# Gated cross-attention block with an FP8-rounded gated feed-forward layer

A Trainium2 kernel in raw Bass, and a series of changes to it. Each change is traced through the code, then its result is given.

The setup gathers and quantises the feed-forward weights; a loop over batches then normalises x, splits queries, keys and values into high and low halves, and runs attention and the feed-forward rows. Attention covers four groups of four heads; 13 key tiles per head (`NT`) give 52 units per group (`UNITS`), and one group's maxima over 52 chunks (`CH`) are computed while the previous group's units run. PE forms scores in PSUM banks 0 and 1, ScalarE takes the exponentials into `pr`, Pool or VectorE subtracts the bf16 high part to fill `prl`, and PE multiplies both parts with `vst`. Stacked operands `kst` and `qst` are filled by DMA from the sync engine and alternate by group. Order between the engines is kept by hand-counted semaphores, most of whose thresholds in the batch loop carry a per-batch base.

## The inputs

The reference program's inputs, by name, type and shape:

~~~text
x: float32 [4, 512, 512]
ctx_2048: float32 [4, 1601, 512]
g_xattn: float32 [1]
g_ffn: float32 [1]
L0_ffn_w_gate: float32 [1408, 512]
L0_ffn_w_up: float32 [1408, 512]
L0_ffn_w_down: float32 [512, 1408]
L0_ffn_up_reorder_index: int32 [512]
L0_ffn_down_reorder_index: int32 [1408]
~~~

## The kernel

This version passes the check below.

~~~python
import concourse.bass as bass
from concourse import mybir
from contextlib import ExitStack
def flamingo_gated_block(nc, x_d, ctx_d, gx_d, gf_d, wg_d, wu_d, wd_d, didx_d, out_d):
    nc.disable_value_cache = True
    f32, f16, bf16, i32 = mybir.dt.float32, mybir.dt.float16, mybir.dt.bfloat16, mybir.dt.int32
    ALU = mybir.AluOpType
    ACT = mybir.ActivationFunctionType
    AX = mybir.AxisListType
    B, S, D = x_d.shape
    SK = ctx_d.shape[1]
    I = wg_d.shape[0]
    P = 128
    H = 16
    HD = D // H
    SCALE = HD ** -0.5
    MASKED = -10000.0
    QT = S // P
    NG, GH = 4, 4
    NEAR = SK - S
    NF = 9
    FL = NEAR // NF
    NT = NF + QT
    KT = [(FL * t, FL) for t in range(NF)] + [(NEAR + P * i, P) for i in range(QT)]
    ST = 3 * HD + 1
    IT = I // P
    DC = D // P
    GC = 4
    CW = I // GC
    FP8_MAX = 448.0
    EXP_BITS = 0x7F800000
    MIN_EXP, ROUND = 2.0 ** -6, 1.5 * 2.0 ** 20
    NEG = -1.0e30
    EPS = 1e-5
    VW = 2 * HD + 1
    LAG = 3
    MAX_AT = 14
    UNITS = GH * NT
    CH = 52
    on_dve = [n % 2 == 1 and (n // UNITS == NG - 1 or not MAX_AT <= n % UNITS < MAX_AT + CH // 2)
              for n in range(NG * UNITS)]
    low_at = [sum(on_dve[m] == on_dve[n] for m in range(n + 1)) for n in range(NG * UNITS)]
    DVE_LOW = sum(on_dve)
    POOL_LOW = NG * UNITS - DVE_LOW
    assert NF * FL == NEAR and IT * P == I
    chunks = []
    for hh in range(GH):
        for qt in range(QT):
            end = NEAR + P * (qt + 1)
            for c in range((end + 511) // 512):
                chunks.append((hh, qt, c, 512 * c, min(512 * c + 512, end)))
    assert len(chunks) == CH
    with ExitStack() as ctx:
        def sb(name, shape, dt=f32):
            return ctx.enter_context(nc.sbuf_tensor(name, shape, dt))
        def sem(name):
            return ctx.enter_context(nc.semaphore(name))
        idf = sb("idf", [P, P])
        idh = sb("idh", [P, P], f16)
        idb = sb("idb", [P, P], bf16)
        onesf = sb("onesf", [P, P])
        later = sb("later", [P, P])
        maskT = sb("maskT", [P, P], bf16)
        floor = sb("floor", [P, GH, QT])
        count = sb("count", [P, QT])
        cneg = sb("cneg", [P, 1])
        half = sb("half", [P, QT])
        gates = sb("gates", [1, 2])
        tg = sb("tg", [P, 2])
        idx = sb("idx", [P, IT], i32)
        wgu = sb("wgu", [P, DC, 2 * I], bf16)
        wdn = sb("wdn", [P, IT, D], bf16)
        wsb = sb("wsb", [P, 2 * I])
        wdb = sb("wdb", [P, D])
        xs = sb("xs", [P, QT, D])
        ctxt = sb("ctxt", [P, NT, D])
        vst = sb("vst", [P, NT, H, VW], f16)
        kTh = sb("kTh", [P, NG, SK], f16)
        kTl = sb("kTl", [P, NG, SK], f16)
        qTh = sb("qTh", [P, NG, S], f16)
        qTl = sb("qTl", [P, NG, S], f16)
        kst = [sb(f"kst{i}", [ST, GH, SK], f16) for i in range(2)]
        qst = [sb(f"qst{i}", [ST, GH, S], f16) for i in range(2)]
        suf = sb("suf", [P, QT, D])
        NP, NL = 6, 4
        pr = sb("pr", [P, NP, S])
        prh = pr[:, :, :].bitcast(bf16).rearrange("p n (s two) -> p n s two", two=2)[:, :, :, 1]
        prl = sb("prl", [P, NL, S], f16)
        oT = sb("oT", [VW, S])
        stat = sb("stat", [P, QT, 6])
        mv = sb("mv", [P, QT, 2])
        ve = sb("ve", [P, QT])
        rstd = sb("rstd", [P, QT])
        mch = sb("mch", [P, GH, QT, 4])
        mg = sb("mg", [P, GH, QT])
        m16 = sb("m16", [P, 2, GH, QT], f16)
        mrow = sb("mrow", [GH, 2, S], f16)
        w = sb("w", [P, 2, GH, QT])
        cmb = sb("cmb", [P, 2, QT, HD])
        den = sb("den", [P, 3, QT])
        qtT = prl[:, 0:3, :].bitcast(bf16).rearrange("p a b -> p (a b)")[:, 0:IT * P].rearrange("p (c n) -> p c n", c=IT)
        qxT = sb("qxT", [P, DC, P], bf16)
        sc = sb("sc", [P, 8])
        flat = ctxt[:, :, :].rearrange("p t d -> p (t d)")
        t_g, t_u, t_v, t_m = (flat[:, i * I:(i + 1) * I] for i in range(4))
        t_q = flat[:, 4 * I:4 * I + I // 2].bitcast(bf16)
        wring = [flat[:, i * D:(i + 1) * D] for i in range(2)]
        wdt = t_u[:, 0:I]
        diag = flat[:, 4 * I + I // 2:4 * I + I // 2 + P]
        ps = ctx.enter_context(nc.psum_tensor("ps", [P, 8, 512], f32))
        def bank16(n, dt):
            return ps[:, n, :].bitcast(dt)
        consts, gin, idx_in = sem("consts"), sem("gin"), sem("idx_in")
        gate_mm, gate_th = sem("gate_mm"), sem("gate_th")
        wrow_in = [sem("wrow_in0"), sem("wrow_in1")]
        wdn_in, wq_ready, wT_mm, wT_sb, wrow_used = (sem(n) for n in ("wdn_in", "wq_ready", "wT_mm", "wT_sb", "wrow_used"))
        dve_s = sem("dve_s")
        x_in, ctx_in = sem("x_in"), sem("ctx_in")
        var_ready, rstd_ready = sem("var_ready"), sem("rstd_ready")
        xl_ready, tp_mm, hi_done, lo_done = sem("xl_ready"), sem("tp_mm"), sem("hi_done"), sem("lo_done")
        vh_done, low_pool, low_dve = sem("vh_done"), sem("low_pool"), sem("low_dve")
        vst_done, suf_mm, suf_done = sem("vst_done"), sem("suf_mm"), sem("suf_done")
        stk = [sem("stk0"), sem("stk1")]
        mx_mm, mx_red, m_ready, mT_mm, mrow_ready = (sem(n) for n in ("mx_mm", "mx_red", "m_ready", "mT_mm", "mrow_ready"))
        mrow_in = [sem("mrow_in0"), sem("mrow_in1")]
        w_done, qk_mm, ex_done, pv_done = sem("w_done"), sem("qk_mm"), sem("ex_done"), sem("pv_done")
        o_ev, o_tr, o_done = sem("o_ev"), sem("o_tr"), sem("o_done")
        qx_ready, qxT_mm, qxT_sb = sem("qx_ready"), sem("qxT_mm"), sem("qxT_sb")
        gu_mm, g_sc, th_done, gu_used = sem("gu_mm"), sem("g_sc"), sem("th_done"), sem("gu_used")
        qt_ready, qtT_mm, qtT_sb, dn_mm = sem("qt_ready"), sem("qtT_mm"), sem("qtT_sb"), sem("dn_mm")
        y_done, out_st = sem("y_done"), sem("out_st")
        NTP = QT + NT
        STK = 6 * GH * 16
        XT = QT * 16
        NJ = 2 * IT + DC
        block = ctx.enter_context(nc.Block())
        def put_shift(sp, b, g):
            sp.wait_ge(mrow_ready, b * NG + g + 1)
            for hh in range(GH):
                sp.dma_start(qst[g % 2][ST - 1:ST, hh, :], mrow[hh:hh + 1, g % 2, :]).then_inc(mrow_in[g % 2], 16)
        def put_stacks(sp, b, g):
            if g >= 2:
                sp.wait_ge(pv_done, b * NG * UNITS + (g - 1) * UNITS)
            for part, (kp, qp) in enumerate(((kTh, qTh), (kTl, qTh), (kTh, qTl))):
                to = slice(HD * part, HD * part + HD)
                for r in range(GH):
                    rows = slice(HD * r, HD * r + HD)
                    sp.dma_start(kst[g % 2][to, r, :], kp[rows, g, :]).then_inc(stk[g % 2], 16)
                    sp.dma_start(qst[g % 2][to, r, :], qp[rows, g, :]).then_inc(stk[g % 2], 16)
        @block.sync
        def _(sp):
            sp.dma_start(idx[:, :], didx_d.rearrange("(p t) -> p t", t=IT)).then_inc(idx_in, 16)
            sp.dma_start(gates[0:1, 0:1], gx_d.rearrange("(a n) -> a n", a=1)).then_inc(gin, 16)
            sp.dma_start(gates[0:1, 1:2], gf_d.rearrange("(a n) -> a n", a=1)).then_inc(gin, 16)
            for o in range(DC):
                sp.wait_ge(wrow_used, 2 * IT + o)
                sp.dma_start(wdt, wd_d[o * P:(o + 1) * P, :]).then_inc(wdn_in, 16)
            sp.wait_ge(wT_sb, NJ)
            with sp.Fori(0, B) as b:
                sp.dma_start(xs[:, :, :], x_d[b].rearrange("(t p) d -> p t d", p=P)).then_inc(x_in, 16)
                sp.dma_start(ctxt[0:FL, 0:NF, :], ctx_d[b, 0:NEAR, :].rearrange("(t p) d -> p t d", p=FL)).then_inc(ctx_in, 16)
                sp.dma_start(ctxt[:, NF:NT, :], ctx_d[b, NEAR:SK, :].rearrange("(t p) d -> p t d", p=P)).then_inc(ctx_in, 16)
                sp.wait_ge(hi_done, b * NTP + NTP)
                sp.wait_ge(lo_done, b * NTP + NTP)
                put_stacks(sp, b, 0)
                put_stacks(sp, b, 1)
                put_shift(sp, b, 0)
                put_shift(sp, b, 1)
                for g in range(2, NG):
                    put_stacks(sp, b, g)
                    put_shift(sp, b, g)
                for qt in range(QT):
                    sp.wait_ge(y_done, b * QT + qt + 1)
                    sp.dma_start(out_d[b, qt * P:(qt + 1) * P, :], xs[:, qt, :]).then_inc(out_st, 16)
                sp.wait_ge(out_st, b * XT + XT)
                sp.nop(nofuse=True)
        @block.gpsimd
        def _(pool):
            nc.gpsimd.memset(idf[:, :], 0.0).then_inc(consts, 1)
            pool.wait_ge(consts, 1)
            nc.gpsimd.memset(onesf[:, :], 1.0).then_inc(consts, 1)
            pool.wait_ge(consts, 2)
            nc.gpsimd.memset(maskT[:, :], 0.0).then_inc(consts, 1)
            pool.wait_ge(consts, 3)
            nc.gpsimd.memset(floor[:, :, :], MASKED / SCALE).then_inc(consts, 1)
            pool.wait_ge(consts, 4)
            nc.gpsimd.memset(cneg[:, :], MASKED).then_inc(consts, 1)
            pool.wait_ge(consts, 5)
            nc.gpsimd.memset(half[:, :], -0.5).then_inc(consts, 1)
            pool.wait_ge(consts, 6)
            nc.gpsimd.memset(vst[:, :, :, 2 * HD:VW], 1.0).then_inc(consts, 1)
            pool.wait_ge(consts, 7)
            nc.gpsimd.memset(kst[0][ST - 1:ST, :, :], 1.0).then_inc(consts, 1)
            pool.wait_ge(consts, 8)
            nc.gpsimd.memset(kst[1][ST - 1:ST, :, :], 1.0).then_inc(consts, 1)
            pool.wait_ge(consts, 9)
            nc.gpsimd.memset(mch[:, :, :, :], -3.0e38).then_inc(consts, 1)
            pool.wait_ge(consts, 10)
            nc.gpsimd.iota(count[:, :], [[-P, QT]], base=S - 1, channel_multiplier=-1,
                           allow_small_or_imprecise_dtypes=True).then_inc(consts, 1)
            pool.wait_ge(consts, 11)
            nc.gpsimd.affine_select(out=idf[:, :], in_=idf[:, :], compare_op=ALU.not_equal, fill=1.0, base=0,
                                    pattern=[[-1, P]], channel_multiplier=1).then_inc(consts, 1)
            pool.wait_ge(consts, 12)
            nc.gpsimd.affine_select(out=maskT[:, :], in_=maskT[:, :], compare_op=ALU.is_ge, fill=NEG, base=0,
                                    pattern=[[1, P]], channel_multiplier=-1).then_inc(consts, 1)
            pool.wait_ge(consts, 13)
            nc.gpsimd.affine_select(out=later[:, :], in_=onesf[:, :], compare_op=ALU.is_gt, fill=0.0, base=0,
                                    pattern=[[-1, P]], channel_multiplier=1).then_inc(consts, 1)
            pool.wait_ge(consts, 14)
            nc.gpsimd.affine_select(out=floor[:, :, :], in_=floor[:, :, :], compare_op=ALU.is_gt, fill=-3.0e38,
                                    base=S - 1, pattern=[[0, GH], [-P, QT]], channel_multiplier=-1).then_inc(consts, 1)
            pool.wait_ge(consts, 15)
            nc.gpsimd.tensor_copy(idh[:, :], idf[:, :]).then_inc(consts, 1)
            pool.wait_ge(consts, 16)
            nc.gpsimd.tensor_copy(idb[:, :], idf[:, :]).then_inc(consts, 1)
            pool.wait_ge(consts, 17)
            pool.wait_ge(idx_in, 16)
            for j in range(2 * IT):
                if j >= 2:
                    pool.wait_ge(wrow_used, j - 1)
                nc.gpsimd.indirect_dma_start(
                    out=wring[j % 2], out_offset=None, in_=(wg_d if j % 2 == 0 else wu_d)[:, :],
                    in_offset=bass.IndirectOffsetOnAxis(ap=idx[:, j // 2:j // 2 + 1], axis=0)).then_inc(wrow_in[j % 2], 16)
            with pool.Fori(0, B) as b:
                pool.wait_ge(var_ready, 2 * b + 1)
                nc.gpsimd.tensor_tensor(rstd[:, :], ve[:, :], half[:, :], ALU.pow).then_inc(rstd_ready, 1)
                for t, (k0, kn) in enumerate(KT):
                    pool.wait_ge(vh_done, b * NT + t + 1)
                    nc.gpsimd.tensor_tensor(vst[0:kn, t, :, HD:2 * HD],
                                            ctxt[0:kn, t, :].rearrange("p (h d) -> p h d", h=H),
                                            vst[0:kn, t, :, 0:HD], ALU.subtract).then_inc(vst_done, 1)
                for n in range(NG * UNITS):
                    if on_dve[n]:
                        continue
                    t = n % NT
                    q0 = max(0, t - NF) * P
                    kn = KT[t][1]
                    if n >= NL:
                        pool.wait_ge(pv_done, b * NG * UNITS + n - NL + 1)
                    pool.wait_ge(ex_done, b * NG * UNITS + n + 1)
                    nc.gpsimd.tensor_tensor(prl[0:kn, n % NL, q0:S], pr[0:kn, n % NP, q0:S], prh[0:kn, n % NP, q0:S],
                                            ALU.subtract).then_inc(low_pool, 1)
                pool.wait_ge(var_ready, 2 * b + 2)
                nc.gpsimd.tensor_tensor(rstd[:, :], ve[:, :], half[:, :], ALU.pow).then_inc(rstd_ready, 1)
        def act_shift(act, b, g):
            act.wait_ge(m_ready, b * NG + g + 1)
            nc.scalar.activation(w[:, g % 2, :, :], m16[:, g % 2, :, :], ACT.Exp, bias=cneg[:, 0:1],
                                 scale=SCALE).then_inc(w_done, 1)
            act.wait_ge(mT_mm, b * NG + g + 1)
            if g >= 2:
                act.wait_ge(mrow_in[g % 2], b * 2 * GH * 16 + (g // 2) * GH * 16)
            nc.scalar.copy(mrow[:, g % 2, :], bank16(7, f16)[0:GH, 0:S]).then_inc(mrow_ready, 1)
        def act_out(act, b, h):
            act.wait_ge(pv_done, b * NG * UNITS + (h + 1) * NT)
            if h >= 1:
                act.wait_ge(o_tr, b * H + h)
            nc.scalar.copy(oT[:, :], ps[0:VW, 2 + h % 2, :]).then_inc(o_ev, 1)
        @block.scalar
        def _(act):
            act.wait_ge(consts, 17)
            act.wait_ge(gate_mm, 1)
            nc.scalar.activation(tg[:, :], ps[:, 3, 0:2], ACT.Tanh).then_inc(gate_th, 1)
            for j in range(NJ):
                act.wait_ge(wT_mm, j + 1)
                if j < 2 * IT:
                    t, c0 = j // 2, (j % 2) * I
                    nc.scalar.copy(wgu[:, :, c0 + t * P:c0 + (t + 1) * P],
                                   bank16(6, bf16)[:, 0:D].rearrange("p (c n) -> p c n", c=DC))
                    nc.scalar.copy(wsb[:, c0 + t * P:c0 + (t + 1) * P], ps[:, 4, 0:P]).then_inc(wT_sb, 1)
                else:
                    o = j - 2 * IT
                    nc.scalar.copy(wdn[:, 0:8, o * P:(o + 1) * P],
                                   bank16(6, bf16).rearrange("p (c n) -> p c n", c=8))
                    nc.scalar.copy(wdn[:, 8:IT, o * P:(o + 1) * P],
                                   bank16(7, bf16)[:, 0:(IT - 8) * P].rearrange("p (c n) -> p c n", n=P))
                    nc.scalar.copy(wdb[:, o * P:(o + 1) * P], ps[:, 4, 0:P]).then_inc(wT_sb, 1)
            with act.Fori(0, B) as b:
                for i in range(NTP):
                    act.wait_ge(tp_mm, b * NTP + i + 1)
                    src = ps[:, 6 + i % 2, :].rearrange("p (g n) -> p g n", g=NG)
                    if i < QT:
                        nc.scalar.copy(qTh[:, :, i * P:(i + 1) * P], src).then_inc(hi_done, 1)
                    else:
                        k0, kn = KT[i - QT]
                        nc.scalar.copy(kTh[:, :, k0:k0 + kn], src[:, :, 0:kn]).then_inc(hi_done, 1)
                for t, (k0, kn) in enumerate(KT):
                    nc.scalar.copy(vst[0:kn, t, :, 0:HD],
                                   ctxt[0:kn, t, :].rearrange("p (h d) -> p h d", h=H)).then_inc(vh_done, 1)
                for qt in range(QT):
                    act.wait_ge(suf_mm, b * QT + qt + 1)
                    nc.scalar.copy(suf[:, qt, :], ps[:, 2 + qt % 2, :]).then_inc(suf_done, 1)
                act_shift(act, b, 0)
                for g in range(NG):
                    for u in range(UNITS):
                        hh, t = divmod(u, NT)
                        q0 = max(0, t - NF) * P
                        kn = KT[t][1]
                        n = g * UNITS + u
                        act.wait_ge(qk_mm, b * NG * UNITS + n + 1)
                        if n >= NP:
                            act.wait_ge(pv_done, b * NG * UNITS + n - NP + 1)
                        nc.scalar.activation(pr[0:kn, n % NP, q0:S], ps[0:kn, n % 2, q0:S], ACT.Exp,
                                             scale=SCALE).then_inc(ex_done, 1)
                        if u == MAX_AT + CH // 2 + 2 and g + 1 < NG:
                            act_shift(act, b, g + 1)
                        if t == LAG and n >= NT:
                            act_out(act, b, g * GH + hh - 1)
                act_out(act, b, H - 1)
                for qt in range(QT):
                    act.wait_ge(qxT_mm, b * QT + qt + 1)
                    nc.scalar.copy(qxT[:, :, :], bank16(6, bf16)[:, 0:D].rearrange("p (c n) -> p c n", c=DC)).then_inc(qxT_sb, 1)
                    for c in range(GC):
                        n = qt * GC + c
                        act.wait_ge(g_sc, b * QT * GC + n + 1)
                        nc.scalar.activation(t_v[:, c * CW:(c + 1) * CW], t_g[:, c * CW:(c + 1) * CW], ACT.Tanh,
                                             scale=0.5).then_inc(th_done, 1)
                    act.wait_ge(qtT_mm, b * QT + qt + 1)
                    nc.scalar.copy(qtT[:, 0:8, :], bank16(6, bf16).rearrange("p (c n) -> p c n", c=8))
                    nc.scalar.copy(qtT[:, 8:IT, :],
                                   bank16(7, bf16)[:, 0:(IT - 8) * P].rearrange("p (c n) -> p c n", n=P)).then_inc(qtT_sb, 1)
        def max_chunk(pe, b, g, j):
            hh, qt, c, k0, k1 = chunks[j]
            n = g * CH + j
            if j == 0:
                pe.wait_ge(stk[g % 2], b * 2 * STK + (g // 2 + 1) * STK)
            if n >= 2:
                pe.wait_ge(mx_red, b * NG * CH + n - 1)
            bank = 4 + n % 2
            d0 = NEAR + P * qt
            lo, hi = max(k0, d0), min(k1, d0 + P)
            last = nc.tensor.matmul(ps[:, bank, 0:k1 - k0], qst[g % 2][0:ST - 1, hh, qt * P:(qt + 1) * P],
                                    kst[g % 2][0:ST - 1, hh, k0:k1], start=True, stop=(hi <= lo))
            if hi > lo:
                last = nc.tensor.matmul(ps[:, bank, lo - k0:hi - k0], maskT[:, :], idb[:, lo - d0:hi - d0],
                                        start=False, stop=True)
            last.then_inc(mx_mm, 1)
        def shift_rows(pe, b, g):
            pe.wait_ge(m_ready, b * NG + g + 1)
            for qt in range(QT):
                last = nc.tensor.transpose(bank16(7, f16)[0:GH, qt * P:(qt + 1) * P], m16[:, g % 2, :, qt], idh[:, :])
            last.then_inc(mT_mm, 1)
        def score_unit(pe, b, g, u):
            hh, t = divmod(u, NT)
            k0, kn = KT[t]
            n = g * UNITS + u
            q0 = max(0, t - NF) * P
            if n >= 2:
                pe.wait_ge(ex_done, b * NG * UNITS + n - 1)
            last = nc.tensor.matmul(ps[0:kn, n % 2, q0:S], kst[g % 2][:, hh, k0:k0 + kn], qst[g % 2][:, hh, q0:S],
                                    start=True, stop=(t < NF))
            if t >= NF:
                last = nc.tensor.matmul(ps[:, n % 2, q0:q0 + P], idb[:, :], maskT[:, :], start=False, stop=True)
            last.then_inc(qk_mm, 1)
        def value_unit(pe, b, g, u):
            hh, t = divmod(u, NT)
            kn = KT[t][1]
            n = g * UNITS + u
            h = g * GH + hh
            q0 = max(0, t - NF) * P
            if t == 0 and h >= 2:
                pe.wait_ge(o_ev, b * H + h - 1)
            if on_dve[n]:
                pe.wait_ge(low_dve, b * DVE_LOW + low_at[n])
            else:
                pe.wait_ge(low_pool, b * POOL_LOW + low_at[n])
            for part, exps in enumerate((prh[0:kn, n % NP, q0:S], prl[0:kn, n % NL, q0:S])):
                last = nc.tensor.matmul(ps[0:VW, 2 + h % 2, q0:S], vst[0:kn, t, h, :], exps,
                                        start=(t == 0 and part == 0), stop=(t == NT - 1 and part == 1))
            last.then_inc(pv_done, 1)
        def turn_out(pe, b, h):
            pe.wait_ge(o_ev, b * H + h + 1)
            if h >= 1:
                pe.wait_ge(o_done, b * H + h)
            pe.nop(nofuse=True)
            for qt in range(QT):
                last = nc.tensor.transpose(ps[:, 6, qt * VW:(qt + 1) * VW],
                                           oT[:, qt * P:(qt + 1) * P], idf[0:VW, 0:VW])
            last.then_inc(o_tr, 1)
        def ffn_tile(pe, b, qt):
            pe.wait_ge(qx_ready, b * QT + qt + 1)
            for c in range(DC):
                last = nc.tensor.transpose(bank16(6, bf16)[:, c * P:(c + 1) * P], t_q[:, c * P:(c + 1) * P], idb[:, :])
            last.then_inc(qxT_mm, 1)
            pe.wait_ge(qxT_sb, b * QT + qt + 1)
            for c in range(GC):
                n = qt * GC + c
                if n >= 2:
                    pe.wait_ge(gu_used, b * QT * GC + n - 1)
                for side in range(2):
                    for k in range(DC):
                        last = nc.tensor.matmul(ps[:, 2 * (n % 2) + side, 0:CW], qxT[:, k, :],
                                                wgu[:, k, side * I + c * CW:side * I + (c + 1) * CW],
                                                start=(k == 0), stop=(k == DC - 1))
                last.then_inc(gu_mm, 1)
            pe.wait_ge(qt_ready, b * QT + qt + 1)
            for c in range(IT):
                last = nc.tensor.transpose(bank16(6 + c // 8, bf16)[:, (c % 8) * P:(c % 8 + 1) * P],
                                           t_q[:, c * P:(c + 1) * P], idb[:, :])
            last.then_inc(qtT_mm, 1)
            pe.wait_ge(qtT_sb, b * QT + qt + 1)
            if qt >= 1:
                pe.wait_ge(y_done, b * QT + qt)
            for c in range(IT):
                last = nc.tensor.matmul(ps[:, 4, :], qtT[:, c, :], wdn[:, c, :], start=(c == 0), stop=(c == IT - 1))
            last.then_inc(dn_mm, 1)
        @block.tensor
        def _(pe):
            pe.wait_ge(consts, 17)
            pe.wait_ge(gin, 32)
            nc.tensor.matmul(ps[:, 3, 0:2], onesf[0:1, :], gates[0:1, :], start=True, stop=True).then_inc(gate_mm, 1)
            for j in range(NJ):
                pe.wait_ge(wq_ready, j + 1)
                if j >= 1:
                    pe.wait_ge(wT_sb, j)
                quant = (t_q[:, 0:D].rearrange("p (c n) -> p c n", c=DC) if j < 2 * IT
                         else t_q.rearrange("p (n c) -> p c n", c=IT))
                for c in range(DC if j < 2 * IT else IT):
                    nc.tensor.transpose(bank16(6 + c // 8, bf16)[:, (c % 8) * P:(c % 8 + 1) * P],
                                        quant[:, c, :], idb[:, :])
                nc.tensor.matmul(ps[:, 4, 0:P], onesf[:, :], diag, start=True, stop=True).then_inc(wT_mm, 1)
            with pe.Fori(0, B) as b:
                for i in range(NTP):
                    if i < QT:
                        pe.wait_ge(xl_ready, b * QT + i + 1)
                        src, kn = pr[:, i % 2, :], P
                    else:
                        if i == QT:
                            pe.wait_ge(ctx_in, b * 32 + 32)
                        kn = KT[i - QT][1]
                        src = ctxt[0:kn, i - QT, :]
                    if i >= 2:
                        pe.wait_ge(lo_done, b * NTP + i - 1)
                    for g in range(NG):
                        last = nc.tensor.transpose(ps[:, 6 + i % 2, g * P:g * P + kn], src[:, g * P:(g + 1) * P],
                                                   idf[0:kn, 0:kn])
                    last.then_inc(tp_mm, 1)
                for qt in range(QT):
                    if qt >= 2:
                        pe.wait_ge(suf_done, b * QT + qt - 1)
                    for i in range(qt, QT):
                        last = nc.tensor.matmul(ps[:, 2 + qt % 2, :], (later if i == qt else onesf)[:, :],
                                                ctxt[:, NF + i, :], start=(i == qt), stop=(i == QT - 1))
                    last.then_inc(suf_mm, 1)
                pe.wait_ge(suf_done, b * QT + QT)
                pe.wait_ge(vst_done, b * NT + NT)
                for j in range(CH):
                    max_chunk(pe, b, 0, j)
                shift_rows(pe, b, 0)
                for g in range(NG):
                    pe.wait_ge(mrow_in[g % 2], b * 2 * GH * 16 + (g // 2 + 1) * GH * 16)
                    for u in range(UNITS + LAG):
                        if u < UNITS:
                            score_unit(pe, b, g, u)
                            if g + 1 < NG and 0 <= u - MAX_AT < CH // 2:
                                max_chunk(pe, b, g + 1, 2 * (u - MAX_AT))
                                max_chunk(pe, b, g + 1, 2 * (u - MAX_AT) + 1)
                            if g + 1 < NG and u == MAX_AT + CH // 2 + 2:
                                shift_rows(pe, b, g + 1)
                        if u >= LAG:
                            value_unit(pe, b, g, u - LAG)
                        if u < UNITS and u % NT == LAG + 3 and g * GH + u // NT >= 1:
                            turn_out(pe, b, g * GH + u // NT - 1)
                turn_out(pe, b, H - 1)
                for qt in range(QT):
                    ffn_tile(pe, b, qt)
        class Steps:
            def __init__(self, dve, base):
                self.dve, self.base, self.n = dve, base, 0
            def step(self, ins):
                ins.then_inc(dve_s, 1)
                self.n += 1
                return ins
            def settle(self):
                self.dve.wait_ge(dve_s, self.base + self.n)
        def round_fp8(s, out, v, m):
            s.settle()
            s.step(nc.vector.tensor_scalar(m.bitcast(i32), v.bitcast(i32), EXP_BITS, None, ALU.bitwise_and))
            s.settle()
            s.step(nc.vector.tensor_scalar(m, m, MIN_EXP, ROUND, ALU.max, ALU.mult))
            s.settle()
            s.step(nc.vector.tensor_tensor(v, v, m, ALU.add))
            s.settle()
            return nc.vector.tensor_tensor(out, v, m, ALU.subtract)
        BATCH_STEPS = 2 * 2 * QT + 2 * NG + 8 * H + 20 * QT
        def norm_stats(dve, s, b, which):
            for qt in range(QT):
                s.step(nc.vector.bn_stats(stat[:, qt, :], xs[:, qt, :]))
            s.settle()
            dve.nop(nofuse=True)
            for qt in range(QT):
                s.step(nc.vector.bn_aggr(mv[:, qt, :], stat[:, qt, :]))
            s.settle()
            nc.vector.tensor_scalar(ve[:, :], mv[:, :, 1], EPS, None, ALU.add).then_inc(var_ready, 1)
            dve.wait_ge(rstd_ready, 2 * b + which + 1)
        def max_reduce(dve, s, b, g, j):
            hh, qt, c, k0, k1 = chunks[j]
            n = g * CH + j
            dve.wait_ge(mx_mm, b * NG * CH + n + 1)
            nc.vector.tensor_reduce(mch[:, hh, qt, c:c + 1], ps[:, 4 + n % 2, 0:k1 - k0], AX.X, ALU.max).then_inc(mx_red, 1)
        def low_part(dve, b, n):
            t = n % NT
            q0, kn = max(0, t - NF) * P, KT[t][1]
            if n >= NL:
                dve.wait_ge(pv_done, b * NG * UNITS + n - NL + 1)
            dve.wait_ge(ex_done, b * NG * UNITS + n + 1)
            nc.vector.tensor_tensor(prl[0:kn, n % NL, q0:S], pr[0:kn, n % NP, q0:S], prh[0:kn, n % NP, q0:S],
                                    ALU.subtract).then_inc(low_dve, 1)
        def max_finish(dve, s, b, g):
            dve.wait_ge(mx_red, b * NG * CH + (g + 1) * CH)
            if g >= 1:
                dve.wait_ge(m_ready, b * NG + g)
            s.step(nc.vector.tensor_reduce(mg[:, :, :], mch[:, :, :, :], AX.X, ALU.max))
            s.settle()
            s.step(nc.vector.tensor_tensor(mg[:, :, :], mg[:, :, :], floor[:, :, :], ALU.max))
            s.settle()
            nc.vector.tensor_scalar(m16[:, g % 2, :, :], mg[:, :, :], -1.0, None, ALU.mult).then_inc(m_ready, 1)
        def join_out(dve, s, b, h):
            g, hh = divmod(h, GH)
            cols = slice(h * HD, (h + 1) * HD)
            ww = w[:, g % 2, hh, :]
            got = ps[:, 6, 0:QT * VW].rearrange("p (t d) -> p t d", t=QT)
            wide = [P, QT, HD]
            dve.wait_ge(w_done, b * NG + g + 1)
            s.settle()
            s.step(nc.vector.tensor_tensor(den[:, 0, :], ww, count[:, :], ALU.mult))
            s.step(nc.vector.tensor_tensor(cmb[:, 0, :, :], suf[:, :, cols], ww.unsqueeze(2).broadcast_to(wide), ALU.mult))
            dve.wait_ge(o_tr, b * H + h + 1)
            s.settle()
            s.step(nc.vector.tensor_tensor(den[:, 1, :], den[:, 0, :], got[:, :, 2 * HD], ALU.add))
            s.step(nc.vector.tensor_tensor(cmb[:, 1, :, :], cmb[:, 0, :, :], got[:, :, 0:HD], ALU.add))
            s.settle()
            nc.vector.tensor_tensor(cmb[:, 1, :, :], cmb[:, 1, :, :], got[:, :, HD:2 * HD], ALU.add).then_inc(o_done, 1)
            s.settle()
            s.step(nc.vector.reciprocal(den[:, 2, :], den[:, 1, :]))
            s.settle()
            s.step(nc.vector.tensor_scalar(den[:, 0, :], den[:, 2, :], tg[:, 0:1], None, ALU.mult))
            s.settle()
            dve.wait_ge(o_done, b * H + h + 1)
            s.step(nc.vector.tensor_tensor(cmb[:, 0, :, :], cmb[:, 1, :, :],
                                           den[:, 0, :].unsqueeze(2).broadcast_to(wide), ALU.mult))
            s.settle()
            s.step(nc.vector.tensor_tensor(xs[:, :, cols], xs[:, :, cols], cmb[:, 0, :, :], ALU.add))
        def ffn_rows(dve, s, b, qt):
            xc, v = pr[:, 0, :], pr[:, 1, :]
            if qt >= 1:
                dve.wait_ge(y_done, b * QT + qt)
            s.step(nc.vector.tensor_scalar(xc, xs[:, qt, :], mv[:, qt, 0:1], rstd[:, qt:qt + 1], ALU.subtract, ALU.mult))
            s.settle()
            s.step(nc.vector.tensor_reduce(sc[:, 0:1], xc, AX.X, ALU.max, apply_absolute_value=True))
            s.settle()
            s.step(nc.vector.tensor_scalar(sc[:, 1:2], sc[:, 0:1], 1.0 / FP8_MAX, None, ALU.mult))
            s.settle()
            s.step(nc.vector.reciprocal(sc[:, 2:3], sc[:, 1:2]))
            s.step(nc.vector.tensor_scalar(sc[:, 3:4], sc[:, 1:2], 0.5, None, ALU.mult))
            s.settle()
            s.step(nc.vector.tensor_scalar(v, xc, sc[:, 2:3], None, ALU.mult))
            round_fp8(s, t_q[:, 0:D], v, t_m[:, 0:D]).then_inc(qx_ready, 1)
            for c in range(GC):
                n = qt * GC + c
                cols = slice(c * CW, (c + 1) * CW)
                dve.wait_ge(gu_mm, b * QT * GC + n + 1)
                nc.vector.scalar_tensor_tensor(t_g[:, cols], ps[:, 2 * (n % 2), 0:CW], sc[:, 1:2], wsb[:, cols],
                                               ALU.mult, ALU.mult).then_inc(g_sc, 1)
                nc.vector.scalar_tensor_tensor(t_u[:, cols], ps[:, 2 * (n % 2) + 1, 0:CW], sc[:, 3:4],
                                               wsb[:, I + c * CW:I + (c + 1) * CW], ALU.mult, ALU.mult).then_inc(gu_used, 1)
            dve.wait_ge(th_done, b * QT * GC + (qt + 1) * GC)
            dve.wait_ge(g_sc, b * QT * GC + (qt + 1) * GC)
            s.step(nc.vector.scalar_tensor_tensor(t_v, t_v, 1.0, t_g, ALU.add, ALU.mult))
            dve.wait_ge(gu_used, b * QT * GC + (qt + 1) * GC)
            s.settle()
            s.step(nc.vector.tensor_tensor(t_v, t_v, t_u, ALU.mult))
            s.settle()
            s.step(nc.vector.tensor_reduce(sc[:, 4:5], t_v, AX.X, ALU.max, apply_absolute_value=True))
            s.settle()
            s.step(nc.vector.tensor_scalar(sc[:, 5:6], sc[:, 4:5], 1.0 / FP8_MAX, None, ALU.mult))
            s.settle()
            s.step(nc.vector.reciprocal(sc[:, 6:7], sc[:, 5:6]))
            s.step(nc.vector.tensor_scalar(sc[:, 7:8], sc[:, 5:6], tg[:, 1:2], None, ALU.mult))
            s.settle()
            s.step(nc.vector.tensor_scalar(t_v, t_v, sc[:, 6:7], None, ALU.mult))
            round_fp8(s, t_q, t_v, t_m).then_inc(qt_ready, 1)
            dve.wait_ge(dn_mm, b * QT + qt + 1)
            s.step(nc.vector.scalar_tensor_tensor(t_m[:, 0:D], ps[:, 4, :], sc[:, 7:8], wdb[:, :], ALU.mult, ALU.mult))
            s.settle()
            nc.vector.tensor_tensor(xs[:, qt, :], xs[:, qt, :], t_m[:, 0:D], ALU.add).then_inc(y_done, 1)
        @block.vector
        def _(dve):
            dve.wait_ge(consts, 17)
            s = Steps(dve, 0)
            for j in range(NJ):
                if j < 2 * IT:
                    dve.wait_ge(wrow_in[j % 2], 16 * (j // 2 + 1))
                    rows, n = wring[j % 2], D
                else:
                    dve.wait_ge(wdn_in, 16 * (j - 2 * IT + 1))
                    rows, n = wdt, I
                if j >= 1:
                    dve.wait_ge(wT_mm, j)
                v, m = t_v[:, 0:n], t_m[:, 0:n]
                s.step(nc.vector.tensor_reduce(sc[:, 0:1], rows, AX.X, ALU.max, apply_absolute_value=True))
                s.settle()
                s.step(nc.vector.tensor_scalar(sc[:, 1:2], sc[:, 0:1], 1.0 / FP8_MAX, None, ALU.mult))
                s.settle()
                s.step(nc.vector.reciprocal(sc[:, 2:3], sc[:, 1:2]))
                s.settle()
                s.step(nc.vector.tensor_scalar(diag, idf[:, :], sc[:, 1:2], None, ALU.mult))
                nc.vector.tensor_scalar(v, rows, sc[:, 2:3], None, ALU.mult).then_inc(wrow_used, 1)
                dve.wait_ge(wrow_used, j + 1)
                round_fp8(s, t_q[:, 0:n], v, m).then_inc(wq_ready, 1)
            setup = s.n
            with dve.Fori(0, B) as b:
                s = Steps(dve, b * BATCH_STEPS + setup)
                dve.wait_ge(x_in, b * 16 + 16)
                norm_stats(dve, s, b, 0)
                for qt in range(QT):
                    if qt >= 2:
                        dve.wait_ge(tp_mm, b * NTP + qt - 1)
                    nc.vector.tensor_scalar(pr[:, qt % 2, :], xs[:, qt, :], mv[:, qt, 0:1], rstd[:, qt:qt + 1],
                                            ALU.subtract, ALU.mult).then_inc(xl_ready, 1)
                for i in range(NTP):
                    dve.wait_ge(hi_done, b * NTP + i + 1)
                    src = ps[:, 6 + i % 2, :].rearrange("p (g n) -> p g n", g=NG)
                    if i < QT:
                        hi, lo, kn = qTh[:, :, i * P:(i + 1) * P], qTl[:, :, i * P:(i + 1) * P], P
                    else:
                        k0, kn = KT[i - QT]
                        hi, lo = kTh[:, :, k0:k0 + kn], kTl[:, :, k0:k0 + kn]
                    nc.vector.tensor_tensor(lo, src[:, :, 0:kn], hi, ALU.subtract).then_inc(lo_done, 1)
                for j in range(CH):
                    max_reduce(dve, s, b, 0, j)
                max_finish(dve, s, b, 0)
                dve.wait_ge(suf_done, b * QT + QT)
                dve.wait_ge(gate_th, 1)
                for g in range(NG):
                    for u in range(UNITS + 1):
                        if g + 1 < NG and 0 <= u - MAX_AT < CH // 2:
                            max_reduce(dve, s, b, g + 1, 2 * (u - MAX_AT))
                            max_reduce(dve, s, b, g + 1, 2 * (u - MAX_AT) + 1)
                        if g + 1 < NG and u == MAX_AT + CH // 2:
                            max_finish(dve, s, b, g + 1)
                        if u >= 1 and on_dve[g * UNITS + u - 1]:
                            low_part(dve, b, g * UNITS + u - 1)
                        if u < UNITS and u % NT == LAG + 4 and g * GH + u // NT >= 1:
                            join_out(dve, s, b, g * GH + u // NT - 1)
                join_out(dve, s, b, H - 1)
                s.settle()
                norm_stats(dve, s, b, 1)
                for qt in range(QT):
                    ffn_rows(dve, s, b, qt)
                assert s.n == BATCH_STEPS, s.n
_INS = ['x', 'ctx_2048', 'g_xattn', 'g_ffn', 'L0_ffn_w_gate', 'L0_ffn_w_up', 'L0_ffn_w_down', 'L0_ffn_down_reorder_index']
def kernel(**inputs):
    import numpy as np
    import concourse.bacc as bacc
    from concourse import mybir as mb
    from concourse.bass_utils import run_bass_kernel_spmd as run
    nc = bacc.Bacc("TRN2", target_bir_lowering=False, num_devices=1)
    arrays, args = {}, []
    for name in _INS:
        a = np.ascontiguousarray(inputs[name])
        arrays[f"in_{name}"] = a
        args.append(nc.dram_tensor(f"in_{name}", a.shape, mb.dt.from_np(a.dtype), kind="ExternalInput").ap())
    out = nc.dram_tensor("out_0", inputs['x'].shape, mb.dt.float32, kind="ExternalOutput").ap()
    flamingo_gated_block(nc, *args, out)
    r = run(nc, [arrays], core_ids=[0])
    return r.results[0]["out_0"]
~~~

## The check

Each version is built for the chip and then run in the instruction-level simulator with its race detector on. The run must end, and the outputs must be finite and agree with the reference within bounds. A version can fail by a data race (a PSUM bank conflict among them), a semaphore race, a deadlock, NaN or inf, wrong values, a read of memory that it has not written, or a refusal by the build. The simulator fills memory that was never written with NaN and refuses most reads of bytes that still belong to an earlier tile.

## Change 1, to the kernel above

~~~diff
--- before.py
+++ after.py
@@ -37,8 +37,7 @@
     MAX_AT = 14
     UNITS = GH * NT
     CH = 52
-    on_dve = [n % 2 == 1 and (n // UNITS == NG - 1 or not MAX_AT <= n % UNITS < MAX_AT + CH // 2)
-              for n in range(NG * UNITS)]
+    on_dve = [n % 4 == 1 for n in range(NG * UNITS)]
     low_at = [sum(on_dve[m] == on_dve[n] for m in range(n + 1)) for n in range(NG * UNITS)]
     DVE_LOW = sum(on_dve)
     POOL_LOW = NG * UNITS - DVE_LOW
@@ -633,7 +632,7 @@
                 dve.wait_ge(suf_done, b * QT + QT)
                 dve.wait_ge(gate_th, 1)
                 for g in range(NG):
-                    for u in range(UNITS + 1):
+                    for u in range(UNITS):
                         if g + 1 < NG and 0 <= u - MAX_AT < CH // 2:
                             max_reduce(dve, s, b, g + 1, 2 * (u - MAX_AT))
                             max_reduce(dve, s, b, g + 1, 2 * (u - MAX_AT) + 1)
@@ -641,7 +640,7 @@
                             max_finish(dve, s, b, g + 1)
                         if u >= 1 and on_dve[g * UNITS + u - 1]:
                             low_part(dve, b, g * UNITS + u - 1)
-                        if u < UNITS and u % NT == LAG + 4 and g * GH + u // NT >= 1:
+                        if u % NT == LAG + 4 and g * GH + u // NT >= 1:
                             join_out(dve, s, b, g * GH + u // NT - 1)
                 join_out(dve, s, b, H - 1)
                 s.settle()
~~~

The change gives VectorE every fourth low-part unit through a new `on_dve` rule, and shortens the VectorE unit loop to `range(UNITS)`, dropping the `u < UNITS` test. Two things are to be checked: whether every unit marked in `on_dve` still gets its `low_part` call within its group, and whether `low_part` calls among the `max_reduce` calls leave no cycle of waits through `low_dve`, `pv_done` and `mx_red`.

`UNITS` is 52, a multiple of 4, so `n % 4 == 1` marks u = 1, 5, ..., 49 in every group: 13 units. `low_part` for unit u - 1 is issued at iteration u, so unit 49 is served at iteration 50, and `range(UNITS)` runs to 51. Iteration 52 would serve only unit 51, and 51 % 4 is 3, so that unit is Pool's. The dropped test is always true in the shorter range. Every marked unit gets its call inside its group.

At iteration u (14 to 39, in the first three groups) VectorE reduces chunks 2(u - 14) and 2(u - 14) + 1, then calls `low_part` for unit u - 1. PE at iteration u issues score u, those two chunks, then `value_unit` of u - 3. The chunks need `mx_red` from VectorE iteration u - 1; the value needs `low_dve` from iteration u - 2 or Pool. `low_part` needs exp u - 1, whose score PE issued at iteration u - 1, and `pv_done` through unit u - 5, from PE iteration u - 2. The reductions need the chunks of PE's own iteration u, which PE issues ahead of its value; each other wait named here leads back to an earlier iteration, so no circle closes.

Verdict: it passes the check.

Result: the version passed the check.

## Change 2, on top of change 1

~~~diff
--- before.py
+++ after.py
@@ -33,14 +33,10 @@
     NEG = -1.0e30
     EPS = 1e-5
     VW = 2 * HD + 1
-    LAG = 3
+    LAG = 2
     MAX_AT = 14
     UNITS = GH * NT
     CH = 52
-    on_dve = [n % 4 == 1 for n in range(NG * UNITS)]
-    low_at = [sum(on_dve[m] == on_dve[n] for m in range(n + 1)) for n in range(NG * UNITS)]
-    DVE_LOW = sum(on_dve)
-    POOL_LOW = NG * UNITS - DVE_LOW
     assert NF * FL == NEAR and IT * P == I
     chunks = []
     for hh in range(GH):
@@ -81,11 +77,12 @@
         kst = [sb(f"kst{i}", [ST, GH, SK], f16) for i in range(2)]
         qst = [sb(f"qst{i}", [ST, GH, S], f16) for i in range(2)]
         suf = sb("suf", [P, QT, D])
-        NP, NL = 6, 4
+        NP, NL = 4, 3
         pr = sb("pr", [P, NP, S])
         prh = pr[:, :, :].bitcast(bf16).rearrange("p n (s two) -> p n s two", two=2)[:, :, :, 1]
         prl = sb("prl", [P, NL, S], f16)
         oT = sb("oT", [VW, S])
+        xl = sb("xl", [P, 2, D])
         stat = sb("stat", [P, QT, 6])
         mv = sb("mv", [P, QT, 2])
         ve = sb("ve", [P, QT])
@@ -97,7 +94,7 @@
         w = sb("w", [P, 2, GH, QT])
         cmb = sb("cmb", [P, 2, QT, HD])
         den = sb("den", [P, 3, QT])
-        qtT = prl[:, 0:3, :].bitcast(bf16).rearrange("p a b -> p (a b)")[:, 0:IT * P].rearrange("p (c n) -> p c n", c=IT)
+        qtT = sb("qtT", [P, IT, P], bf16)
         qxT = sb("qxT", [P, DC, P], bf16)
         sc = sb("sc", [P, 8])
         flat = ctxt[:, :, :].rearrange("p t d -> p (t d)")
@@ -117,7 +114,7 @@
         x_in, ctx_in = sem("x_in"), sem("ctx_in")
         var_ready, rstd_ready = sem("var_ready"), sem("rstd_ready")
         xl_ready, tp_mm, hi_done, lo_done = sem("xl_ready"), sem("tp_mm"), sem("hi_done"), sem("lo_done")
-        vh_done, low_pool, low_dve = sem("vh_done"), sem("low_pool"), sem("low_dve")
+        vh_done, pl_done = sem("vh_done"), sem("pl_done")
         vst_done, suf_mm, suf_done = sem("vst_done"), sem("suf_mm"), sem("suf_done")
         stk = [sem("stk0"), sem("stk1")]
         mx_mm, mx_red, m_ready, mT_mm, mrow_ready = (sem(n) for n in ("mx_mm", "mx_red", "m_ready", "mT_mm", "mrow_ready"))
@@ -230,8 +227,6 @@
                                             ctxt[0:kn, t, :].rearrange("p (h d) -> p h d", h=H),
                                             vst[0:kn, t, :, 0:HD], ALU.subtract).then_inc(vst_done, 1)
                 for n in range(NG * UNITS):
-                    if on_dve[n]:
-                        continue
                     t = n % NT
                     q0 = max(0, t - NF) * P
                     kn = KT[t][1]
@@ -239,7 +234,7 @@
                         pool.wait_ge(pv_done, b * NG * UNITS + n - NL + 1)
                     pool.wait_ge(ex_done, b * NG * UNITS + n + 1)
                     nc.gpsimd.tensor_tensor(prl[0:kn, n % NL, q0:S], pr[0:kn, n % NP, q0:S], prh[0:kn, n % NP, q0:S],
-                                            ALU.subtract).then_inc(low_pool, 1)
+                                            ALU.subtract).then_inc(pl_done, 1)
                 pool.wait_ge(var_ready, 2 * b + 2)
                 nc.gpsimd.tensor_tensor(rstd[:, :], ve[:, :], half[:, :], ALU.pow).then_inc(rstd_ready, 1)
         def act_shift(act, b, g):
@@ -359,10 +354,7 @@
             q0 = max(0, t - NF) * P
             if t == 0 and h >= 2:
                 pe.wait_ge(o_ev, b * H + h - 1)
-            if on_dve[n]:
-                pe.wait_ge(low_dve, b * DVE_LOW + low_at[n])
-            else:
-                pe.wait_ge(low_pool, b * POOL_LOW + low_at[n])
+            pe.wait_ge(pl_done, b * NG * UNITS + n + 1)
             for part, exps in enumerate((prh[0:kn, n % NP, q0:S], prl[0:kn, n % NL, q0:S])):
                 last = nc.tensor.matmul(ps[0:VW, 2 + h % 2, q0:S], vst[0:kn, t, h, :], exps,
                                         start=(t == 0 and part == 0), stop=(t == NT - 1 and part == 1))
@@ -422,7 +414,7 @@
                 for i in range(NTP):
                     if i < QT:
                         pe.wait_ge(xl_ready, b * QT + i + 1)
-                        src, kn = pr[:, i % 2, :], P
+                        src, kn = xl[:, i % 2, :], P
                     else:
                         if i == QT:
                             pe.wait_ge(ctx_in, b * 32 + 32)
@@ -497,14 +489,6 @@
             n = g * CH + j
             dve.wait_ge(mx_mm, b * NG * CH + n + 1)
             nc.vector.tensor_reduce(mch[:, hh, qt, c:c + 1], ps[:, 4 + n % 2, 0:k1 - k0], AX.X, ALU.max).then_inc(mx_red, 1)
-        def low_part(dve, b, n):
-            t = n % NT
-            q0, kn = max(0, t - NF) * P, KT[t][1]
-            if n >= NL:
-                dve.wait_ge(pv_done, b * NG * UNITS + n - NL + 1)
-            dve.wait_ge(ex_done, b * NG * UNITS + n + 1)
-            nc.vector.tensor_tensor(prl[0:kn, n % NL, q0:S], pr[0:kn, n % NP, q0:S], prh[0:kn, n % NP, q0:S],
-                                    ALU.subtract).then_inc(low_dve, 1)
         def max_finish(dve, s, b, g):
             dve.wait_ge(mx_red, b * NG * CH + (g + 1) * CH)
             if g >= 1:
@@ -541,7 +525,7 @@
             s.settle()
             s.step(nc.vector.tensor_tensor(xs[:, :, cols], xs[:, :, cols], cmb[:, 0, :, :], ALU.add))
         def ffn_rows(dve, s, b, qt):
-            xc, v = pr[:, 0, :], pr[:, 1, :]
+            xc, v = xl[:, 0, :], xl[:, 1, :]
             if qt >= 1:
                 dve.wait_ge(y_done, b * QT + qt)
             s.step(nc.vector.tensor_scalar(xc, xs[:, qt, :], mv[:, qt, 0:1], rstd[:, qt:qt + 1], ALU.subtract, ALU.mult))
@@ -615,7 +599,7 @@
                 for qt in range(QT):
                     if qt >= 2:
                         dve.wait_ge(tp_mm, b * NTP + qt - 1)
-                    nc.vector.tensor_scalar(pr[:, qt % 2, :], xs[:, qt, :], mv[:, qt, 0:1], rstd[:, qt:qt + 1],
+                    nc.vector.tensor_scalar(xl[:, qt % 2, :], xs[:, qt, :], mv[:, qt, 0:1], rstd[:, qt:qt + 1],
                                             ALU.subtract, ALU.mult).then_inc(xl_ready, 1)
                 for i in range(NTP):
                     dve.wait_ge(hi_done, b * NTP + i + 1)
@@ -638,8 +622,6 @@
                             max_reduce(dve, s, b, g + 1, 2 * (u - MAX_AT) + 1)
                         if g + 1 < NG and u == MAX_AT + CH // 2:
                             max_finish(dve, s, b, g + 1)
-                        if u >= 1 and on_dve[g * UNITS + u - 1]:
-                            low_part(dve, b, g * UNITS + u - 1)
                         if u % NT == LAG + 4 and g * GH + u // NT >= 1:
                             join_out(dve, s, b, g * GH + u // NT - 1)
                 join_out(dve, s, b, H - 1)
~~~

The change returns all low parts to Pool under `pl_done`, cuts `LAG`, `NP` and `NL`, and gives `xl` and `qtT` their own buffers. Two things are to be checked: whether the waits on `ex_done`, `pl_done` and `pv_done` free each `pr` and `prl` slot before reuse without a cycle, and whether every rewrite of `xl` and `qtT` is ordered after its last read.

With `NP, NL = 4, 3`, unit n uses `pr` slot n % 4 and `prl` slot n % 3. ScalarE's exponential n waits for `pv_done` n - 3, so unit n - 4 is multiplied; that matmul had waited for `pl_done` n - 3, so Pool's read of the slot is over too. Pool waits for `pv_done` n - 2, which frees `prl` from unit n - 3. PE at iteration u issues score u, then value u - 2. This value needs Pool unit u - 2, hence exponential u - 2 and value u - 5; that exponential needs score u - 2 and value u - 6. PE has issued all of these scores and values earlier. `act_out`, now at t = 2, waits for the previous head's last value, which PE issues at t = 1 or at the end of that head's group, so no cycle forms.

`xl` slot qt % 2 is rewritten after `tp_mm` covers row qt - 2. Before `ffn_rows`, VectorE has waited on `hi_done` for every transpose. Later rows wait for `y_done`, which follows `dn_mm` and hence `qx_ready`. ScalarE rewrites `qtT` after the next `qtT_mm`, which PE reaches through the next `qx_ready`, given after VectorE waited for the previous `dn_mm`. Across batches `x_in` follows `out_st`, which follows `y_done`.

Verdict: it passes the check.

Result: the version passed the check.

## Change 3, on top of change 2

~~~diff
--- before.py
+++ after.py
@@ -354,19 +354,17 @@
             q0 = max(0, t - NF) * P
             if t == 0 and h >= 2:
                 pe.wait_ge(o_ev, b * H + h - 1)
-            pe.wait_ge(pl_done, b * NG * UNITS + n + 1)
-            for part, exps in enumerate((prh[0:kn, n % NP, q0:S], prl[0:kn, n % NL, q0:S])):
-                last = nc.tensor.matmul(ps[0:VW, 2 + h % 2, q0:S], vst[0:kn, t, h, :], exps,
-                                        start=(t == 0 and part == 0), stop=(t == NT - 1 and part == 1))
-            last.then_inc(pv_done, 1)
+            pe.wait_ge(ex_done, b * NG * UNITS + n + 1)
+            nc.tensor.matmul(ps[0:HD + 1, 2 + h % 2, q0:S], vst[0:kn, t, h, :], pr[0:kn, n % NP, q0:S],
+                             start=(t == 0), stop=(t == NT - 1)).then_inc(pv_done, 1)
         def turn_out(pe, b, h):
             pe.wait_ge(o_ev, b * H + h + 1)
             if h >= 1:
                 pe.wait_ge(o_done, b * H + h)
             pe.nop(nofuse=True)
             for qt in range(QT):
-                last = nc.tensor.transpose(ps[:, 6, qt * VW:(qt + 1) * VW],
-                                           oT[:, qt * P:(qt + 1) * P], idf[0:VW, 0:VW])
+                last = nc.tensor.transpose(ps[:, 6, qt * (HD + 1):(qt + 1) * (HD + 1)],
+                                           oT[:, qt * P:(qt + 1) * P], idf[0:HD + 1, 0:HD + 1])
             last.then_inc(o_tr, 1)
         def ffn_tile(pe, b, qt):
             pe.wait_ge(qx_ready, b * QT + qt + 1)
~~~

The change makes `value_unit` issue one matmul directly on `pr` after `ex_done`, with `HD + 1` output rows, and narrows the transposes in `turn_out` to match. Two things are to be checked: whether the `vst` and `pr` operands agree with each other in dtype and with the output in shape, and whether `act_out` and `join_out` read only what `value_unit` and `turn_out` write, at the same strides.

`vst` is `f16` with last dimension `VW`, and `VW = 2 * HD + 1` is 65 because four heads of `HD` = 32 rows fill 128 partitions. The stationary operand `vst[0:kn, t, h, :]` therefore has 65 free columns: 32 high, 32 residual, and the ones column 64. The Trainium skill ("TensorE: Matmul & The Clock Gate") gives a matmul as `lhsT.T @ rhs`, so these become 65 output partitions. The output `ps[0:HD + 1, 2 + h % 2, q0:S]` names 33. The operands also differ in dtype, since `pr` is `f32`.

`act_out` still copies `ps[0:VW, ...]`, 32 rows more than the output names. `turn_out` pairs the 65 partitions of `oT` with `idf[0:HD + 1, 0:HD + 1]` and packs at stride 33, while `join_out` reads at stride 65 with the denominator at column 64.

Those later faults are not reached first. With `LAG = 2`, PE builds `value_unit` at u = 2, and `turn_out` only at u = 18. The build stops at the first value matmul, on 65 against 33.

Verdict: the build refuses it.

Result: the version was refused by the build.

~~~text
AssertionError: matmul output partition dimension mismatch: expected 65 (lhsT free dimension), but got 33
  line 644, in kernel: flamingo_gated_block(nc, *args, out)
  line 396, in flamingo_gated_block: @block.tensor
  line 450, in _: value_unit(pe, b, g, u - LAG)
  line 358, in value_unit: nc.tensor.matmul(ps[0:HD + 1, 2 + h % 2, q0:S], vst[0:kn, t, h, :], pr[0:kn, n % NP, q0:S],
~~~

## Change 4, to the kernel above

~~~diff
--- before.py
+++ after.py
@@ -138,15 +138,6 @@
             sp.wait_ge(mrow_ready, b * NG + g + 1)
             for hh in range(GH):
                 sp.dma_start(qst[g % 2][ST - 1:ST, hh, :], mrow[hh:hh + 1, g % 2, :]).then_inc(mrow_in[g % 2], 16)
-        def put_stacks(sp, b, g):
-            if g >= 2:
-                sp.wait_ge(pv_done, b * NG * UNITS + (g - 1) * UNITS)
-            for part, (kp, qp) in enumerate(((kTh, qTh), (kTl, qTh), (kTh, qTl))):
-                to = slice(HD * part, HD * part + HD)
-                for r in range(GH):
-                    rows = slice(HD * r, HD * r + HD)
-                    sp.dma_start(kst[g % 2][to, r, :], kp[rows, g, :]).then_inc(stk[g % 2], 16)
-                    sp.dma_start(qst[g % 2][to, r, :], qp[rows, g, :]).then_inc(stk[g % 2], 16)
         @block.sync
         def _(sp):
             sp.dma_start(idx[:, :], didx_d.rearrange("(p t) -> p t", t=IT)).then_inc(idx_in, 16)
@@ -157,18 +148,24 @@
                 sp.dma_start(wdt, wd_d[o * P:(o + 1) * P, :]).then_inc(wdn_in, 16)
             sp.wait_ge(wT_sb, NJ)
             with sp.Fori(0, B) as b:
+                sp.wait_ge(out_st, b * XT)
                 sp.dma_start(xs[:, :, :], x_d[b].rearrange("(t p) d -> p t d", p=P)).then_inc(x_in, 16)
                 sp.dma_start(ctxt[0:FL, 0:NF, :], ctx_d[b, 0:NEAR, :].rearrange("(t p) d -> p t d", p=FL)).then_inc(ctx_in, 16)
                 sp.dma_start(ctxt[:, NF:NT, :], ctx_d[b, NEAR:SK, :].rearrange("(t p) d -> p t d", p=P)).then_inc(ctx_in, 16)
                 sp.wait_ge(hi_done, b * NTP + NTP)
                 sp.wait_ge(lo_done, b * NTP + NTP)
-                put_stacks(sp, b, 0)
-                put_stacks(sp, b, 1)
-                put_shift(sp, b, 0)
-                put_shift(sp, b, 1)
-                for g in range(2, NG):
-                    put_stacks(sp, b, g)
-                    put_shift(sp, b, g)
+                for g in range(NG):
+                    if g >= 2:
+                        sp.wait_ge(pv_done, b * NG * UNITS + (g - 1) * UNITS)
+                    for r in range(GH):
+                        rows = slice(HD * r, HD * r + HD)
+                        for part, (kp, qp) in enumerate(((kTh, qTh), (kTl, qTh), (kTh, qTl))):
+                            to = slice(HD * part, HD * part + HD)
+                            sp.dma_start(kst[g % 2][to, r, :], kp[rows, g, :]).then_inc(stk[g % 2], 16)
+                            sp.dma_start(qst[g % 2][to, r, :], qp[rows, g, :]).then_inc(stk[g % 2], 16)
+                    if g >= 1:
+                        put_shift(sp, b, g - 1)
+                put_shift(sp, b, NG - 1)
                 for qt in range(QT):
                     sp.wait_ge(y_done, b * QT + qt + 1)
                     sp.dma_start(out_d[b, qt * P:(qt + 1) * P, :], xs[:, qt, :]).then_inc(out_st, 16)
~~~

The change inlines `put_stacks` with its loops swapped, issues each `put_shift` after the next group's stack copies, and adds an `out_st` wait at the top of the batch loop. Two things are to be checked: whether the `pv_done` wait ahead of each delayed `put_shift` can be met without that shift, and whether the `stk` counts and `kst`/`qst` reuse still match the waits in `max_chunk` and `score_unit`.

The sync queue now issues stacks 0, stacks 1, shift 0, a wait for `pv_done` 52, stacks 2, shift 1, a wait for 104, stacks 3, shift 2, shift 3 (counts per batch). `pv_done` 52 needs group 0 only, whose row came from shift 0; shift 1 is first needed by PE at the start of group 1. Its `mrow_ready` is given by `act_shift` at u = 42 of group 0. Likewise 104 needs shift 1, already issued, and shift 2 serves group 2. `act_shift` for groups 2 and 3 waits on `mrow_in` from shifts 0 and 1, both landed by then. No shift lies behind a wait that needs it.

Each group issues 3 × 4 × 2 = 24 copies, adding 384 to `stk[g % 2]`, and `STK = 6 * GH * 16` is 384; swapping the loops keeps that. Stacks 2 overwrite `kst[0]` and `qst[0]` after the last value of group 0, which PE issues after all of that group's scores, and matmuls complete in program order. Shifts touch only row `ST - 1`, and shifts 2 and 3, issued after the wait for 104, overwrite it after groups 0 and 1 have read it. The added wait, `b * XT`, is already met by the previous batch's closing wait.

Verdict: it passes the check.

Result: the version passed the check.
